# A change to a kernel

A Trainium2 kernel in raw Bass. Each change is traced through the code before it is run; then its result is given, and at the end why.

## The inputs

From the reference program:

~~~python
kernel_name = 'mk_gnn_resnorm_d1_gnn_r32_7b1ed2'
~~~

The reference program's inputs, by name, type and shape:

~~~text
x: float32 [50000, 160]
src: int32 [50000]
dst: int32 [50000]
edge_attr_16: float32 [50000, 16]
edge_attr_4: float32 [50000, 4]
node_vec1: float32 [50000, 1]
L0_gnn_Wfc1: float32 [16, 64]
L0_gnn_Wfc2: float32 [64, 192]
L0_gnn_Wsc0: float32 [64, 64]
L0_gnn_Wsc1: float32 [32, 32]
L0_gnn_Wl1_0: float32 [64, 64]
L0_gnn_Wl1_1: float32 [32, 32]
L0_gnn_Wl2_s: float32 [96, 64]
L0_gnn_Wl2_v: float32 [96, 32]
L0_gnn_Wa: float32 [96, 1]
~~~

## The kernel

This version passes the check below. Parts that the changes do not touch are left out, as marked.

~~~python
from contextlib import ExitStack
import concourse.bass as bass
from concourse import mybir
P = 128
F32 = mybir.dt.float32
I32 = mybir.dt.int32
ALU = mybir.AluOpType
ACT = mybir.ActivationFunctionType
AX_X = mybir.AxisListType.X
MUL0, MUL1 = 64, 32
VEC = 3 * MUL1
D = MUL0 + VEC
FC_IN, FC_H = 16, 64
HID = MUL0 + MUL1
BLOCK = 8
PAIRS = BLOCK // 2
QUAD = 4
GAT_RING = 3
FIRST = 3
GROUP = 4
RING = 4
X_RING = 6
REST = 6
EPS = 1e-5
XW = 1 + D
G_TURNED = MUL1
G_SPREAD = MUL1 + XW
G_Q = 0, G_SPREAD + MUL0 + 1
G_X1 = G_Q[0] + MUL1, G_Q[1] + MUL1
G_A = G_X1[0] + VEC, G_SPREAD + MUL0
G_X0 = G_A[0] + 1
GW = 2 * (G_X1[1] - G_X1[0])
GATE, CNT, LABEL = 0, 1 + D, 2 + D
SW = 2 + D
AW = 3 + D
RCNT, GRA = SW, SW + 1
HALF = 64
WP = 60
WC_ROWS = 3
WINDOW = WC_ROWS * WP
Y_A = MUL1
Y_C = Y_A + 1 + D
YW = Y_C + 1 + MUL0
W_H = 0
W_W = W_H + PAIRS * P
W_E0 = W_W + 2 * P
W_E1 = W_E0 + P
W_YA = W_E1 + P
W_Y1 = W_YA + MUL1 + 1 + MUL0
W_SA = W_Y1 + VEC + 1 + MUL0
W_SB = W_SA + P
WC = W_SB + P
LAST = D - P
def gnn_kernel(nc, turned, spread, x_g, src_t, dst_t, dst_rows, sh_t, ea_t, weights, out):
    NP = turned.shape[0]
    T = src_t.shape[1]
    NB = T // BLOCK
    NQ = T // 2
    NS = T // QUAD
    NG = NP // (P * GROUP)
    NT = NP // P
    EP = T * P
    BASE = EP + WINDOW
    ROWS = NP + P
    EARLY = -(-RING * GROUP * WINDOW // (BLOCK * P))
    FILL = max(f for f in range(1, 9) if ROWS // P % f == 0)
    CH = 4
    assert NB > 2 * FIRST and NG // RING > 2 and NG % 2 == 0 and T <= 512 and NT < CH * P
    inv8, inv32 = MUL0 ** -0.5, MUL1 ** -0.5
    inv96 = HID ** -0.5
    inv_fc = FC_H ** -0.5
    rows = nc.dram_tensor("rows", [BASE + ROWS, AW], F32, kind="Internal").ap()
    starts_dram = nc.dram_tensor("starts_dram", [CH * P], F32, kind="Internal").ap()
    with ExitStack() as ctx:
        def sb(name, shape, dt=F32):
            return ctx.enter_context(nc.sbuf_tensor(name, shape, dt))
        def sem(name):
            return ctx.enter_context(nc.semaphore(name))
        ps = ctx.enter_context(nc.psum_tensor("ps", [P, 8, 512], F32))
        wt = sb("wt", [P, WC])
# ... lines 81 to 90 left out
        eas = sb("eas", [P, NB, P])
# ... lines 92 to 114 left out
        g_same = sb("g_same", [P, P])
        g_junk = sb("g_junk", [P, P])
        g_later = sb("g_later", [P, 1])
        g_spare = sb("g_spare", [P, 1])
        g_moved = sb("g_moved", [P, 1])
        g_row = sb("g_row", [P, 1], I32)
        g_sum = sb("g_sum", [P, AW])
        g_label = sb("g_label", [P, ROWS // P])
        gat = sb("gat", [P, GAT_RING * 2, GW])
        sha = sb("sha", [P, 4, QUAD, 4])
        qprod = sb("qprod", [P, QUAD, 3, MUL1])
        t_sb = sb("t_sb", [P, 2, 3, 2, P])
        h_sb = sb("h_sb", [P, 2, 2, P])
        e_sb = sb("e_sb", [P, 2, 4 * P])
        mid = sb("mid", [P, 2, 2, 2, 2, P])
        z = sb("z", [P, 2, 2, 1 + D])
        msg = sb("msg", [P, BLOCK, AW])
        xin = sb("xin", [P, X_RING, GROUP, XW])
        win = sb("win", [P, RING, 2, WC_ROWS, AW])
# ... lines 134 to 149 left out
        def scratch(tile, first, dims, dt=F32):
            flat = tile[:].rearrange("p g k w -> p (g k w)")[:, first:first + dims[0] * dims[1]]
            return flat.bitcast(dt).rearrange("p (a b) -> p a b", b=dims[1])
        below = scratch(fin, 0, (CH, T))
        seq = scratch(res, 0, (2, T), I32)
        greater = scratch(res, 2 * T, (1, T)).squeeze(1)
        picked = scratch(res, 3 * T, (CH, P), I32)
        picked_below = scratch(res, 3 * T + CH * P, (CH, P))
        t_ps = ps[:, 0:2, 0:3 * P].rearrange("p k (c e) -> p k c e", e=P)
        h_ps = ps[:, 0:2, 3 * P:4 * P]
        e_ps = ps[:, 2:4, :]
        w_ps = ps[:, 4:6, :]
        y_ps = ps[:, 6:8, 0:YW]
        heads_ps = ps[:, 6:8, YW:YW + T // 2]
        wrong_ps = ps[0:1, 6, YW + T // 2:YW + T // 2 + 1]
        g_ps = ps[:, 7, 0:SW]
        xt_ps = ps[:, 0:2, :].rearrange("p c (k e) -> p (c k) e", e=P)
        agg_ps = [ps[:, n:n + 2, :].rearrange("p c (k e) -> p (c k) e", k=2) for n in (2, 6)]
        sca_ps = ps[:, 4, :].rearrange("p (k w) -> p k w", k=GROUP)
        scb_ps = ps[:, 5, 0:P].rearrange("p (k w) -> p k w", k=GROUP)
        srcs_in = sem("srcs_in")
        tables_in = sem("tables_in")
        rest_in = sem("rest_in")
        weights_in = sem("weights_in")
        order_in = sem("order_in")
# ... lines 175 to 214 left out
        t_out = sem("t_out")
        h_out = sem("h_out")
        e_ready = sem("e_ready")
        e_out = [sem(f"e_out{t}") for t in range(2)]
# ... lines 219 to 224 left out
        msg_ready = [sem(f"msg_ready{t}") for t in range(2)]
# ... lines 226 to 262 left out
        block = ctx.enter_context(nc.Block())
        def edge_steps(step, between={}):
            for d in range(NS + 3):
                step(d)
                if d in between:
                    between[d]()
        def alive(d, behind):
            return 0 <= d - behind < NS
        def node_steps(engine, step):
            for g in range(NG + 8):
                step(g // RING, g % RING)
        def group_alive(i, b, behind):
            return not isinstance(i, int) or 0 <= RING * i + b - behind < NG
        def group_has(i, b, behind):
            return not isinstance(i, int) or RING * i + b - behind >= 0
        def groups(i, b, behind=0):
            return RING * i + (b - behind + 1)
        def side(h):
            return slice(h * HALF, h * HALF + WP)
        def block_rows(ap, first):
            return ap[bass.ds(first * P, P), :]
        @block.sync
        def _(sp):
# ... lines 286 to 289 left out
            sp.dma_start(srcs[:], src_t).then_inc(srcs_in, 16)
            sp.dma_start(wt[:], weights).then_inc(weights_in, 16)
            sp.dma_start(ea_all[:, first[1]], ea_t[:, first[1]]).then_inc(weights_in, 16)
            sp.dma_start(sh_all[:, first[0]], sh_t[:, first[0]]).then_inc(tables_in, 16)
# ... lines 294 to 298 left out
            for n in range(2):
                sp.dma_start(seq[:, n, :], dst_rows[n:n + EP].rearrange("(p k) -> p k", p=P)
                             ).then_inc(order_in, 16)
            sp.wait_ge(gathered[BLOCK - 1], 16)
            sp.dma_start(sh_all[:, rest], sh_t[:, rest]).then_inc(rest_in, 16)
            for n in range(REST):
                part = slice((2 + (NB - 2) * n // REST) * P, (2 + (NB - 2) * (n + 1) // REST) * P)
                sp.dma_start(ea_all[:, part], ea_t[:, part]).then_inc(rest_in, 16)
            sp.wait_ge(pads_ready, 1)
            sp.dma_start(rows[EP:BASE, :].rearrange("(p c) w -> p (c w)", c=WC_ROWS),
                         pads[:].rearrange("p c w -> p (c w)")).then_inc(pads_out, 16)
            def store_messages(i):
                for half in range(2):
                    sp.wait_ge(msg_ready[1], PAIRS * i + (2 * half + 2))
                    sp.dma_start(
                        rows[bass.ds(i * (BLOCK * P) + half * (4 * P), 4 * P), :].rearrange(
                            "(p n) w -> p (n w)", n=4),
                        msg[:, 4 * half:4 * half + 4, :].rearrange("p n w -> p (n w)")
                    ).then_inc(messages_out[half], 16)
            store_messages(0)
            sp.wait_ge(starts_ready, 1)
            with nc.allow_non_contiguous_dma("one number of each tile of nodes, once"):
                sp.dma_start(starts_dram.rearrange("(c p o) -> p c o", p=P, o=1),
                             starts[:].unsqueeze(2)).then_inc(starts_out, 16)
            sp.wait_ge(starts_out, 16)
            sp.dma_start(start_row[:], starts_dram.rearrange("(o n) -> o n", o=1)
                         ).then_inc(starts_in, 16)
            def load_nodes(g):
                n = g % X_RING
                sp.dma_start(xin[:, n].rearrange("p k w -> p (k w)"), block_rows(x_g, g)
                             ).then_inc(x_in[n], 16)
# ... lines 330 to 348 left out
            with sp.If(is_general != 0):
                store_messages(NB - 1)
                for half in range(2):
                    sp.wait_ge(messages_out[half], 16 * NB)
                sp.wait_ge(pads_out, 16)
                sp.wait_ge(zeros_set, 2)
# ... lines 355 to 363 left out
                def load_tile(t):
                    sp.dma_start(g_msg[:], rows[bass.ds(t * P, P), :]).then_inc(g_loaded, 16)
                    sp.dma_start(g_dst[:], dst_rows[bass.ds(t * P, P)].partition_broadcast(P)
                                 ).then_inc(g_loaded, 16)
# ... lines 368 to 374 left out
            with sp.Else():
                for half in range(2):
                    sp.wait_ge(messages_out[half], 16 * EARLY)
                for b in range(RING):
                    load_windows(0, b)
                store_messages(NB - 1)
                for half in range(2):
                    sp.wait_ge(messages_out[half], 16 * NB)
                sp.wait_ge(pads_out, 16)
            def step(i, b):
                if group_alive(i, b, 0):
                    if group_has(i, b, RING):
                        load_windows(i, b)
                    if group_has(i, b, RING) and group_alive(i, b, RING - X_RING):
                        sp.wait_ge(pre_ready, groups(i, b, RING))
                        sp.wait_ge(ra_ready, groups(i, b, RING))
                        load_nodes(RING * (i - 1) + b + X_RING)
                if b % 2 == 1 and group_alive(i, b, 8):
                    sp.wait_ge(fin_ready, groups(i, b, 8))
                    sp.dma_start(block_rows(out, i * (RING // 2) + (b - 9) // 2),
                                 fin[:, b - 1:b + 1].rearrange("p g k w -> p (g k w)")
                                 ).then_inc(stored[b // 2], 16)
# ... lines 397 to 400 left out
        def _(pool):
            nc.gpsimd.memset(ident[:], 0.0).then_inc(consts_set, 1)
            nc.gpsimd.memset(msg[:, :, CNT], 1.0).then_inc(consts_ready, 1)
            nc.gpsimd.memset(ones[:], 1.0).then_inc(consts_ready, 1)
            nc.gpsimd.memset(eps[:], EPS).then_inc(consts_ready, 1)
# ... lines 406 to 410 left out
            def more_constants():
# ... lines 412 to 430 left out
                nc.gpsimd.affine_select(out=later_mask[:], in_=later_mask[:],
                                        compare_op=ALU.is_gt, fill=0.0, base=0,
                                        pattern=[[1, P]], channel_multiplier=-1
                                        ).then_inc(mask_ready, 1)
            def step(d):
                if not alive(d, 0):
                    return
                for k in range(2):
                    slot = d % GAT_RING * 2 + k
                    if d >= GAT_RING:
                        pool.wait_ge(t_ready, 2 * (d - GAT_RING) + k + 1)
                    pool.sem_inc(gather_go, 1)
                    for t, of, first in ((0, turned, G_TURNED), (1, spread, G_SPREAD)):
                        tile = QUAD * d + 2 * k + t
                        pool.indirect_dma_start(
                            out=gat[:, slot, first:first + of.shape[1]], out_offset=None, in_=of,
                            in_offset=bass.IndirectOffsetOnAxis(ap=srcs[:, tile:tile + 1], axis=0)
                        ).then_inc(gathered[2 * slot + t], 16)
            def find_windows():
                pool.wait_ge(at_tile_i_ready, 1)
                for c in range(CH):
                    pool.indirect_dma_start(
                        out=picked[:, c, :], out_offset=None,
                        in_=dst_rows.rearrange("(t p) -> t p", p=P),
                        in_offset=bass.IndirectOffsetOnAxis(ap=at_tile_i[:, c:c + 1], axis=0)
                    ).then_inc(picked_in, 16)
            edge_steps(step, {0: more_constants, 3: find_windows})
            pool.wait_ge(prepared, 1)
            with pool.If(pool.value_load(general_i[0:1, 0:1], min_val=0, max_val=1) != 0):
                with pool.Fori(0, T) as t:
# ... lines 461 to 463 left out
                    pool.indirect_dma_start(
                        out=rows, out_offset=bass.IndirectOffsetOnAxis(ap=g_row[:, 0:1], axis=0),
                        in_=g_sum[:], in_offset=None, compute_op=ALU.add).then_inc(g_added, 16)
            def step(i, b):
                b0, b3 = b % 2, (b - 3) % 2
                if group_alive(i, b, 0):
                    n = (RING * i + b) % X_RING
                    pool.wait_ge(x_in[n], 16 * ((RING * i + b) // X_RING + 1))
                    if group_has(i, b, 2):
                        pool.wait_ge(xt_ready, groups(i, b, 2))
                    nc.gpsimd.tensor_tensor(
                        xa[:, b0, GROUP, :].rearrange("p (k w) -> p k w", k=GROUP),
                        xin[:, n, :, 1 + P:XW],
                        xin[:, n, :, 0:1].broadcast_to([P, GROUP, LAST]), ALU.mult)
                    nc.gpsimd.tensor_tensor(
                        xa[:, b0, 0:GROUP, :], xin[:, n, :, 1:1 + P],
                        xin[:, n, :, 0:1].broadcast_to([P, GROUP, P]), ALU.mult
                    ).then_inc(xa_ready, 1)
                    pool.wait_ge(win_in[b], 16 * GROUP * (i + 1))
                    if group_has(i, b, 2):
                        pool.wait_ge(hot_ready, groups(i, b, 2))
                    nc.gpsimd.tensor_tensor(
                        lab[:, b0], win[:, b, :, :, LABEL],
                        tile_base[:, bass.ds((RING * i + b) * 2, 2)].unsqueeze(2)
                        .broadcast_to([P, 2, WC_ROWS]), ALU.subtract).then_inc(lab_ready, 1)
                if group_alive(i, b, 3):
                    slot = (b - 3) % RING
                    pool.wait_ge(agg_ready, groups(i, b, 3))
                    pool.wait_ge(pre_ready, groups(i, b, 3))
                    if group_has(i, b, 3 + RING):
                        pool.wait_ge(fin_ready, groups(i, b, 3 + RING))
                    nc.gpsimd.tensor_tensor(res[:, slot], agg[:, b3], pre[:, b3], ALU.add
                                            ).then_inc(res_ready, 1)
            node_steps(pool, step)
        @block.tensor
        def _(pe):
            pe.wait_ge(weights_in, 32)
            pe.wait_ge(consts_ready, 4)
            pe.wait_ge(wy_ready, 8)
            def turn(q, k):
                p = 2 * q + k
                row = q % 2 * 2 + k
                if p >= 2:
                    pe.wait_ge(h_out, p - 1)
                    pe.wait_ge(t_out, p - 1)
                nc.tensor.matmul(h_ps[:, k], wt[:, W_H + row * P:W_H + (row + 1) * P],
                                 eas[:, q // 2, :], start=True, stop=True)
                pe.wait_ge(q_ready, q + 1)
                slot = q % GAT_RING * 2 + k
                nc.tensor.transpose(t_ps[:, k, 0, :], gat[:, slot, G_X0:G_X0 + P], ident[:])
                for t in range(2):
                    last = nc.tensor.transpose(t_ps[:, k, 1 + t, :],
                                               gat[:, slot, G_Q[t]:G_Q[t] + P], ident[:])
                last.then_inc(t_ready, 1)
            def weigh(q):
                b = q % 2
                pe.wait_ge(t_out, 2 * q + 2)
                if q >= 1:
                    for t in range(2):
                        pe.wait_ge(e_out[t], q)
                for t in range(2):
                    nc.tensor.matmul(e_ps[:, t, 2 * P:4 * P], wt[:, W_E1:W_E1 + P],
                                     t_sb[:, b, 1 + t].rearrange("p k e -> p (k e)"),
                                     start=True, stop=True)
                for t in range(2):
                    half = slice(t * MUL0, (t + 1) * MUL0)
                    last = nc.tensor.matmul(e_ps[:, t, 0:2 * P], wt[half, W_E0:W_E0 + P],
                                            t_sb[half, b, 0].rearrange("p k e -> p (k e)"),
                                            start=True, stop=True)
                last.then_inc(e_ready, 1)
                pe.wait_ge(h_out, 2 * q + 2)
                if q >= 1:
                    for t in range(2):
                        pe.wait_ge(mid_ready[t], q)
                for c in range(2):
                    w = W_W + c * P
                    for t in range(2):
                        half = slice(t * FC_H, (t + 1) * FC_H)
                        last = nc.tensor.matmul(w_ps[:, t, 2 * c * P:2 * (c + 1) * P],
                                                wt[half, w:w + P],
                                                h_sb[half, b].rearrange("p k e -> p (k e)"),
                                                start=True, stop=True)
                last.then_inc(w_ready, 1)
            def combine(q, k):
                p = 2 * q + k
                if p == 0:
                    pe.wait_ge(heads_out, 2)
                for t in range(2):
                    pe.wait_ge(mid_ready[t], q + 1)
                    if p >= 1:
                        pe.wait_ge(msg_ready[t], p)
                    nc.tensor.matmul(y_ps[:, t, 0:W_Y1 - W_YA], mid[:, q % 2, t, 0, k, :],
                                     wy[:, 0:W_Y1 - W_YA], start=True, stop=True)
                    nc.tensor.matmul(y_ps[:, t, W_Y1 - W_YA:YW], mid[:, q % 2, t, 1, k, :],
                                     wy[:, W_Y1 - W_YA:W_SA - W_YA],
                                     start=True, stop=True).then_inc(y_ready[t], 1)
            def step(d):
                if alive(d, 3):
                    combine(d - 3, 0)
                if alive(d, 0):
                    for k in range(2):
                        turn(d, k)
                if alive(d, 3):
                    combine(d - 3, 1)
                if alive(d, 1):
                    weigh(d - 1)
            def spread_heads():
                pe.wait_ge(heads_ready, 1)
                for n in range(2):
                    last = nc.tensor.matmul(heads_ps[:, n, :], ones[0:1, :],
                                            heads[:, n * (T // 2):(n + 1) * (T // 2)],
                                            start=True, stop=True)
                last.then_inc(heads_spread, 1)
                pe.wait_ge(wrong_ready, 1)
                nc.tensor.matmul(wrong_ps, wrong[:], ones[:, 0:1], start=True,
                                 stop=True).then_inc(wrong_summed, 1)
            def wait_rest():
                pe.wait_ge(rest_in, 16 + 16 * REST)
            edge_steps(step, {1: spread_heads, 3: wait_rest})
            pe.wait_ge(prepared, 1)
            with pe.If(pe.value_load(general_i[0:1, 0:1], min_val=0, max_val=1) != 0):
                with pe.Fori(0, T) as t:
                    pe.wait_ge(g_same_ready, t + 1)
                    nc.tensor.matmul(g_ps, g_same[:], g_msg[:, 0:SW], start=True,
                                     stop=True).then_inc(g_summed, 1)
            def step(i, b):
                if group_alive(i, b, 0):
                    if group_has(i, b, 1):
                        pe.wait_ge(xt_out, groups(i, b, 1))
                    pe.wait_ge(xa_ready, groups(i, b))
                    for k in range(GROUP + 1):
                        last = nc.tensor.transpose(xt_ps[:, k, :], xa[:, b % 2, k, :], ident[:])
                    last.then_inc(xt_ready, 1)
                if group_alive(i, b, 1):
                    b1 = (b - 1) % 2
                    pe.wait_ge(hot_ready, groups(i, b, 1))
                    if group_has(i, b, 3):
                        pe.wait_ge(agg_ready, groups(i, b, 3))
                    for k in range(2):
                        for c in range(WC_ROWS):
                            for h in range(2):
                                last = nc.tensor.matmul(
                                    agg_ps[b1][:, 2 * h + k, 0:SW], hot[side(h), b1, k, c, :],
                                    win[side(h), (b - 1) % RING, k, c, 0:SW],
                                    start=c == 0, stop=c == WC_ROWS - 1)
                    last.then_inc(agg_done, 1)
                    pe.wait_ge(xt_out, groups(i, b, 1))
                    if group_has(i, b, 2):
                        pe.wait_ge(pre_ready, groups(i, b, 2))
                    for k in range(GROUP):
                        nc.tensor.matmul(sca_ps[:, k, :], xt[:, b1, k, :],
                                         wy[:, W_SA - W_YA:W_SB - W_YA], start=True, stop=True)
                    last = nc.tensor.matmul(scb_ps.rearrange("p k w -> p (k w)"),
                                            xt[:, b1, GROUP, :],
                                            wy[:, W_SB - W_YA:WC - W_YA], start=True, stop=True)
                    last.then_inc(sc_ready, 1)
            for t in range(2):
                pe.wait_ge(msg_ready[t], NQ)
            node_steps(pe, step)
        @block.scalar
        def _(act):
            act.wait_ge(consts_ready, 4)
            nc.scalar.activation(std[:, 0, 0:1], eps[:], ACT.Silu).then_inc(table_ready, 1)
            def take_turned(q, k):
                p, b = 2 * q + k, q % 2
                act.wait_ge(t_ready, p + 1)
                if q >= 2:
                    act.wait_ge(w_ready, q - 1)
                    act.wait_ge(e_ready, q - 1)
                nc.scalar.activation(h_sb[:, b, k, :], h_ps[:, k], ACT.Silu,
                                     scale=FC_IN ** -0.5).then_inc(h_out, 1)
                nc.scalar.activation(t_sb[:, b, :, k, :], t_ps[:, k], ACT.Copy).then_inc(t_out, 1)
            def take_second(q, k):
                p = 2 * q + k
                for t in range(2):
                    act.wait_ge(y_ready[t], p + 1)
                    if p >= 2:
                        act.wait_ge(msg_ready[t], p - 1)
                    nc.scalar.activation(z[:, k, t, 0:1 + MUL0], y_ps[:, t, Y_C:YW],
                                         ACT.Copy).then_inc(zc_ready[t], 1)
            def step(d):
                if alive(d, 3):
                    take_second(d - 3, 0)
                if alive(d, 0):
                    for k in range(2):
                        take_turned(d, k)
                if alive(d, 3):
                    take_second(d - 3, 1)
                if alive(d, 1):
                    q = d - 1
                    act.wait_ge(e_ready, q + 1)
                    for t in range(2):
                        if q >= 1:
                            act.wait_ge(mid_ready[t], q)
                        nc.scalar.activation(e_sb[:, t, :], e_ps[:, t], ACT.Copy
                                             ).then_inc(e_out[t], 1)
            edge_steps(step)
            def step(i, b):
                b0, b1 = b % 2, (b - 1) % 2
                if group_alive(i, b, 5):
                    past = (b - 5) % RING
                    act.wait_ge(stats_ready, groups(i, b, 5))
                    if group_has(i, b, 5 + RING):
                        act.wait_ge(rstd_ready, groups(i, b, 5 + RING))
                    else:
                        act.wait_ge(table_ready, 1)
                    nc.scalar.activation(std[:, past], stats[:, past, :, 2], ACT.Sqrt,
                                         scale=1.0 / D, bias=eps[:, 0:1]).then_inc(std_ready, 1)
                if group_alive(i, b, 0):
                    act.wait_ge(xt_ready, groups(i, b))
                    if group_has(i, b, 2):
                        act.wait_ge(sc_ready, groups(i, b, 2))
                    nc.scalar.activation(xt[:, b0, 0:GROUP].rearrange("p k e -> p (k e)"),
                                         ps[:, 0, :], ACT.Copy)
                    nc.scalar.activation(xt[:, b0, GROUP], xt_ps[:, GROUP, :], ACT.Copy
                                         ).then_inc(xt_out, 1)
                if group_alive(i, b, 2):
                    act.wait_ge(coef_ready, groups(i, b, 2))
                    if group_has(i, b, 4):
                        act.wait_ge(res_ready, groups(i, b, 4))
                    for k in range(GROUP):
                        last = nc.scalar.activation(agg[:, b0, k, :], agg_ps[b0][:, k, 1:1 + D],
                                                    ACT.Copy, scale=coef[:, b0, k:k + 1])
                    last.then_inc(agg_ready, 1)
                if group_alive(i, b, 5):
                    act.wait_ge(shift_ready, groups(i, b, 5))
                    if past % 2 == 0 and group_has(i, b, 5 + RING):
                        act.wait_ge(stored[past // 2], 16 * (i + (b - 5 - past) // RING))
                    for k in range(GROUP):
                        last = nc.scalar.activation(fin[:, past, k, :], res[:, past, k, :],
                                                    ACT.Identity, bias=shift[:, past, k:k + 1],
                                                    scale=rstd[:, past, k:k + 1])
                    last.then_inc(fin_ready, 1)
            node_steps(act, step)
        @block.vector
        def _(dve):
            dve.wait_ge(weights_in, 32)
            nc.vector.tensor_scalar(wy[:, 0:W_Y1 - W_YA], wt[:, W_YA:W_Y1], inv_fc * inv8 * inv96,
                                    None, ALU.mult).then_inc(wy_ready, 1)
            nc.vector.tensor_scalar(wy[0:MUL1, W_Y1 - W_YA:W_SA - W_YA], wt[0:MUL1, W_Y1:W_SA],
                                    inv_fc * inv32 * inv96 * 3 ** -0.5, None,
                                    ALU.mult).then_inc(wy_ready, 1)
            for m in range(3):
                part = slice((m + 1) * MUL1, (m + 2) * MUL1)
                nc.vector.tensor_scalar(wy[part, W_Y1 - W_YA:W_SA - W_YA], wt[part, W_Y1:W_SA],
                                        inv_fc * inv32 * inv96, None,
                                        ALU.mult).then_inc(wy_ready, 1)
            nc.vector.tensor_scalar(wy[0:MUL0, W_SA - W_YA:W_SB - W_YA], wt[0:MUL0, W_SA:W_SB],
                                    inv8, None, ALU.mult).then_inc(wy_ready, 1)
            nc.vector.tensor_scalar(wy[MUL0:P, W_SA - W_YA:W_SB - W_YA], wt[MUL0:P, W_SA:W_SB],
                                    inv32, None, ALU.mult).then_inc(wy_ready, 1)
            nc.vector.tensor_scalar(wy[:, W_SB - W_YA:WC - W_YA], wt[:, W_SB:WC], inv32,
                                    None, ALU.mult).then_inc(wy_ready, 1)
            dve.wait_ge(tables_in, 32)
            nc.vector.tensor_copy(dsts[:], dsts_i[:]).then_inc(dsts_ready, 1)
            dve.wait_ge(consts_ready, 4)
            dve.wait_ge(dsts_ready, 1)
            def slots(q):
                return slice(q % GAT_RING * 2, q % GAT_RING * 2 + 2)
            def prepare(q):
                ring = q % 4
                for n in range(QUAD):
                    dve.wait_ge(gathered[q % GAT_RING * QUAD + n], 16 * (q // GAT_RING + 1))
                if q >= 4:
                    dve.wait_ge(msg_ready[1], 2 * (q - 4) + 2)
                step = G_A[1] - G_A[0]
                a = gat[:, slots(q), G_A[0]:G_A[0] + 2 * step].rearrange(
                    "p k (t w) -> p k t w", t=2)[:, :, :, 0:1]
                nc.vector.tensor_tensor(
                    sha[:, ring].rearrange("p (k t) m -> p k t m", t=2),
                    shs[:, QUAD * q:QUAD * (q + 1), :].rearrange("p (k t) m -> p k t m", t=2),
                    a.broadcast_to([P, 2, 2, 4]), ALU.mult).then_inc(sha_ready, 1)
                tiles = gat[:, slots(q), :].rearrange("p k (t w) -> p (k t) w", t=2)
                if q >= 1:
                    dve.wait_ge(q_ready, q)
                dve.wait_ge(sha_ready, q + 1)
                nc.vector.tensor_tensor(
                    qprod[:],
                    tiles[:, :, G_X1[0]:G_X1[0] + VEC].rearrange("p t (m u) -> p t m u", m=3),
                    sha[:, ring, :, 1:4].unsqueeze(3).broadcast_to([P, QUAD, 3, MUL1]),
                    ALU.mult).then_inc(qprod_ready, 1)
                dve.wait_ge(qprod_ready, q + 1)
                nc.vector.tensor_reduce(tiles[:, :, G_Q[0]:G_Q[0] + MUL1],
                                        qprod[:].rearrange("p t m u -> p t u m"), AX_X,
                                        ALU.add).then_inc(q_ready, 1)
            def multiply(q, t):
                dve.wait_ge(w_ready, q + 1)
                dve.wait_ge(e_out[t], q + 1)
                if q >= 2:
                    dve.wait_ge(y_ready[t], 2 * (q - 2) + 2)
                nc.vector.tensor_tensor(
                    mid[:, q % 2, t].rearrange("p c k e -> p (c k e)"), w_ps[:, t], e_sb[:, t],
                    ALU.mult).then_inc(mid_ready[t], 1)
            def label(q):
                half = slice(q % 2 * QUAD, (q % 2 + 1) * QUAD)
                if q >= 2:
                    dve.wait_ge(messages_out[q % 2], 16 * (q // 2))
                nc.vector.tensor_copy(msg[:, half, LABEL], dsts[:, QUAD * q:QUAD * (q + 1)]
                                      ).then_inc(label_ready, 1)
            def finish(q, k):
                p, ring = 2 * q + k, q % 4
                for t in range(2):
                    n = 2 * k + t
                    dve.wait_ge(zc_ready[t], p + 1)
                    if p >= 2:
                        dve.wait_ge(msg_ready[t], p - 1)
                    nc.vector.tensor_tensor(
                        z[:, k, t, 1 + MUL0:].rearrange("p (m v) -> p m v", m=3),
                        y_ps[:, t, 0:MUL1].unsqueeze(1).broadcast_to([P, 3, MUL1]),
                        sha[:, ring, n, 1:4].unsqueeze(2).broadcast_to([P, 3, MUL1]),
                        ALU.mult).then_inc(zb_ready[t], 1)
                    dve.wait_ge(zb_ready[t], p + 1)
                    nc.vector.scalar_tensor_tensor(
                        out=msg[:, q % 2 * QUAD + n, 0:1 + D], in0=y_ps[:, t, Y_A:Y_C],
                        scalar=sha[:, ring, n, 0:1], in1=z[:, k, t, :],
                        op0=ALU.mult, op1=ALU.add).then_inc(msg_ready[t], 1)
            def step(d):
                if alive(d, 2):
                    multiply(d - 2, 0)
                if alive(d, 3):
                    label(d - 3)
                    finish(d - 3, 0)
                if alive(d, 2):
                    multiply(d - 2, 1)
                if alive(d, 3):
                    finish(d - 3, 1)
                if alive(d, -1):
                    prepare(d + 1)
            def prepare_order():
                dve.wait_ge(order_in, 48)
                nc.vector.tensor_copy(heads[:], heads_i[:]).then_inc(heads_ready, 1)
                nc.vector.tensor_tensor(greater, seq[:, 0, :], seq[:, 1, :],
                                        ALU.is_gt).then_inc(greater_ready, 1)
                dve.wait_ge(iotas_set, 7)
                for ap in (column, tile_base, bound, node_base, g_label, g_spare):
                    nc.vector.tensor_copy(ap[:], ap[:].bitcast(I32)).then_inc(iotas_ready, 1)
                dve.wait_ge(greater_ready, 1)
                nc.vector.tensor_reduce(wrong[:], greater, AX_X, ALU.add
                                        ).then_inc(wrong_ready, 1)
            def prepare_tiles():
                dve.wait_ge(heads_spread, 1)
                dve.wait_ge(wrong_summed, 1)
# ... lines 806 to 821 left out
                nc.vector.tensor_copy(at_tile_i[:], at_tile[:]).then_inc(at_tile_i_ready, 1)
            def clear():
                nc.vector.memset(zeros[:], 0.0).then_inc(zeros_set, 1)
                nc.vector.memset(g_sum[:], 0.0).then_inc(zeros_set, 1)
            def prepare_starts():
                dve.wait_ge(picked_in, 16 * CH)
                nc.vector.tensor_tensor(picked_below, picked,
                                        bound[:].unsqueeze(2).broadcast_to([P, CH, P]),
                                        ALU.is_lt).then_inc(picked_below_ready, 1)
                dve.wait_ge(picked_below_ready, 1)
                nc.vector.tensor_reduce(in_tile[:], picked_below, AX_X, ALU.add
                                        ).then_inc(in_tile_ready, 1)
                dve.wait_ge(in_tile_ready, 1)
                nc.vector.scalar_tensor_tensor(out=starts[:], in0=at_tile[:], scalar=float(P),
                                               in1=in_tile[:], op0=ALU.mult, op1=ALU.add
                                               ).then_inc(starts_ready, 1)
# ... lines 838 to 853 left out
                nc.vector.tensor_tensor(moved_start[:], node_base[:], start_row[:, 0:NT],
                                        ALU.subtract).then_inc(moved_start_ready, 1)
                dve.wait_ge(general_ready, 1)
                nc.vector.tensor_copy(general_i[:], general[:])
                dve.wait_ge(moved_start_ready, 1)
                nc.vector.scalar_tensor_tensor(out=start_i[:], in0=moved_start[:],
                                               scalar=general[:, 0:1],
                                               in1=start_row[:, 0:NT], op0=ALU.mult, op1=ALU.add
                                               ).then_inc(prepared, 1)
            def wait_rest():
                dve.wait_ge(rest_in, 16 + 16 * REST)
            prepare(0)
            edge_steps(step, {0: prepare_order, 1: prepare_tiles, 2: wait_rest, 3: clear,
                              4: prepare_starts, 6: prepare_flag})
            dve.wait_ge(prepared, 1)
            with dve.If(dve.value_load(general_i[0:1, 0:1], min_val=0, max_val=1) != 0):
                dve.wait_ge(mask_ready, 1)
                dve.wait_ge(zeros_set, 2)
                with dve.Fori(0, T) as t:
                    dve.wait_ge(g_loaded, 32 * t + 32)
                    nc.vector.tensor_scalar(g_same[:], g_dst[:], g_msg[:, LABEL:AW], None,
                                            ALU.is_equal).then_inc(g_same_ready, 1)
# ... lines 876 to 893 left out
            def take_stats(b, c):
                return nc.vector.bn_stats(
                    stats[:, b, 2 * c:2 * c + 2, :].rearrange("p k n -> p (k n)"),
                    res[:, b, 2 * c:2 * c + 2, :].rearrange("p k w -> p w k"))
            def step(i, b):
                b0, past = b % 2, (b - 5) % RING
                if group_alive(i, b, 2):
                    nodes = (RING * i + b - 2) % X_RING
                    g = groups(i, b, 2)
                    dve.wait_ge(agg_done, g)
                    nc.vector.tensor_scalar(cnt[:, b0], agg_ps[b0][:, :, CNT], 1.0, None,
                                            ALU.max).then_inc(cnt_ready, 1)
                    dve.wait_ge(sc_ready, g)
                    if group_has(i, b, 4):
                        dve.wait_ge(res_ready, groups(i, b, 4))
                    for sc, n, w in ((sca_ps, 0, P), (scb_ps, P, LAST)):
                        last = nc.vector.tensor_tensor(
                            pre[:, b0, :, n:n + w], sc, xin[:, nodes, :, 1 + n:1 + n + w],
                            ALU.add)
                    last.then_inc(pre_ready, 1)
                    dve.wait_ge(cnt_ready, g)
                    nc.vector.reciprocal(agg_ps[b0][:, :, RCNT], cnt[:, b0]
                                         ).then_inc(rcnt_ready, 1)
                if group_alive(i, b, 4):
                    dve.wait_ge(res_ready, groups(i, b, 4))
                    if group_has(i, b, 4 + RING):
                        dve.wait_ge(shift_ready, groups(i, b, 4 + RING))
                    take_stats(b, 0)
                if group_alive(i, b, 2):
                    dve.wait_ge(rcnt_ready, g)
                    nc.vector.tensor_tensor(ra[:, b0], agg_ps[b0][:, :, RCNT], xin[:, nodes, :, 0],
                                            ALU.mult).then_inc(ra_ready, 1)
                if group_alive(i, b, 4):
                    take_stats(b, 1).then_inc(stats_ready, 1)
                if group_alive(i, b, 2):
                    dve.wait_ge(ra_ready, g)
                    nc.vector.tensor_tensor(agg_ps[b0][:, :, GRA], agg_ps[b0][:, :, GATE],
                                            ra[:, b0], ALU.mult).then_inc(gra_ready, 1)
                if group_alive(i, b, 5):
                    dve.wait_ge(std_ready, groups(i, b, 5))
                    if group_has(i, b, 5 + RING):
                        dve.wait_ge(fin_ready, groups(i, b, 5 + RING))
                    nc.vector.reciprocal(rstd[:, past], std[:, past]).then_inc(rstd_ready, 1)
                if group_alive(i, b, 2):
                    dve.wait_ge(gra_ready, g)
                    nc.vector.tensor_tensor(coef[:, b0], agg_ps[b0][:, :, GRA], ra[:, b0],
                                            ALU.mult).then_inc(coef_ready, 1)
                if group_alive(i, b, 0):
                    dve.wait_ge(lab_ready, groups(i, b))
                    if group_has(i, b, 2):
                        dve.wait_ge(agg_done, groups(i, b, 2))
                    nc.vector.tensor_tensor(
                        hot[:, b0].rearrange("p k c e -> p (k c) e"),
                        column[:].unsqueeze(1).broadcast_to([P, 2 * WC_ROWS, P]),
                        lab[:, b0].rearrange("p k c -> p (k c)").unsqueeze(2)
                        .broadcast_to([P, 2 * WC_ROWS, P]), ALU.is_equal).then_inc(hot_ready, 1)
                if group_alive(i, b, 5):
                    dve.wait_ge(rstd_ready, groups(i, b, 5))
                    nc.vector.scalar_tensor_tensor(
                        out=shift[:, past], in0=stats[:, past, :, 1], scalar=-1.0,
                        in1=rstd[:, past], op0=ALU.mult, op1=ALU.mult
                    ).then_inc(shift_ready, 1)
            node_steps(dve, step)
def pack_weights(np, Wfc1, Wfc2, Wsc0, Wsc1, Wl1_0, Wl1_1, Wl2_s, Wl2_v, Wa):
    w = np.zeros((P, WC), np.float32)
    for pair in range(PAIRS):
        for s in range(2):
            row = (2 * pair + s) * FC_IN
            col = W_H + pair * P + s * FC_H
            w[row:row + FC_IN, col:col + FC_H] = Wfc1
    for s in range(2):
        half = slice(s * MUL0, (s + 1) * MUL0)
        rows = slice(s * FC_H, (s + 1) * FC_H)
        w[rows, W_W:W_W + P] = Wfc2[:, 0:P]
        col = W_W + P
        w[rows, col:col + MUL1] = Wfc2[:, P + MUL1:]
        for m in range(3):
            w[rows, col + (m + 1) * MUL1:col + (m + 2) * MUL1] = Wfc2[:, P:P + MUL1]
        for c in range(2):
            w[half, W_E0 + c * MUL0:W_E0 + (c + 1) * MUL0] = Wl1_0
    w[MUL0:P, W_YA:W_YA + MUL1] = Wl2_v[:MUL0]
    w[0:MUL0, W_YA + MUL1] = Wa[:MUL0, 0]
    w[0:MUL0, W_YA + MUL1 + 1:W_Y1] = Wl2_s[:MUL0]
    for m in range(3):
        part = slice((m + 1) * MUL1, (m + 2) * MUL1)
        w[part, W_E1 + part.start:W_E1 + part.stop] = Wl1_1
        w[part, W_Y1 + m * MUL1:W_Y1 + (m + 1) * MUL1] = Wl2_v[MUL0:]
    w[0:MUL1, W_E1:W_E1 + MUL1] = Wl1_1
    w[0:MUL1, W_Y1 + VEC] = Wa[MUL0:, 0]
    w[0:MUL1, W_Y1 + VEC + 1:W_SA] = Wl2_s[MUL0:]
    w[0:MUL0, W_SA:W_SA + MUL0] = Wsc0
    for n in range(2):
        part = slice(MUL0 + n * MUL1, MUL0 + (n + 1) * MUL1)
        w[part, W_SA + part.start:W_SA + part.stop] = Wsc1
    for n in range(4):
        part = slice(n * MUL1, (n + 1) * MUL1)
        w[part, W_SB + part.start:W_SB + part.stop] = Wsc1
    return w
def by_component(v):
    return v.reshape(-1, MUL1, 3).transpose(0, 2, 1).reshape(-1, VEC)
def unpack(out):
    out = out.reshape(-1, P, 2 * GROUP, D).transpose(0, 2, 1, 3).reshape(-1, D).copy()
    out[:, MUL0:] = out[:, MUL0:].reshape(-1, 3, MUL1).transpose(0, 2, 1).reshape(-1, VEC)
    return out
def kernel(x, src, dst, edge_attr_16, edge_attr_4, node_vec1, **weights):
    import numpy as np
    import concourse.bacc as bacc
    from concourse.bass_utils import run_bass_kernel_spmd
    x, src, dst, ea, sh, a = (np.asarray(v) for v in
                              (x, src, dst, edge_attr_16, edge_attr_4, node_vec1))
    named = {k.removeprefix("L0_gnn_"): np.asarray(v) for k, v in weights.items()}
    N, E = x.shape[0], src.shape[0]
    NP = (N // (2 * GROUP * P) + 1) * 2 * GROUP * P
    T = -(-E // (BLOCK * P)) * BLOCK
    EP = T * P
    def rows(v, n, fill=0):
        return np.concatenate([v, np.full((n - v.shape[0],) + v.shape[1:], fill, v.dtype)])
    def tiles(v):
        v = v.reshape(T // 4, P, 4, -1).transpose(1, 0, 2, 3)
        return np.ascontiguousarray(v).reshape(P, -1)
    def by_group(v, n):
        return np.ascontiguousarray(v.reshape(-1, n, P, v.shape[1]).transpose(0, 2, 1, 3)
                                    ).reshape(v.shape[0] // n, -1)
    dst_p = rows(dst, EP, NP - 1)
    x0, x1 = x[:, :MUL0], by_component(x[:, MUL0:])
    gap = np.zeros((N, MUL1), x.dtype)
    arrays = {
        "turned": rows(np.concatenate([x1, a, x0], 1), NP),
        "spread": rows(np.concatenate([x0, a, gap, x1], 1), NP),
        "x_g": by_group(rows(np.concatenate([a, x0, x1], 1), NP), GROUP),
        "src_t": tiles(rows(src, EP)),
        "dst_t": tiles(dst_p),
        "dst_rows": rows(dst, EP + P, NP - 1),
        "sh_t": tiles(rows(sh, EP)),
        "ea_t": np.ascontiguousarray(
            rows(ea, EP).reshape(T // BLOCK, 2, P, 4, FC_IN).transpose(1, 3, 4, 0, 2)
        ).reshape(P, T // BLOCK * P),
        "weights": pack_weights(np, **named),
    }
    nc = bacc.Bacc("TRN2", target_bir_lowering=False, num_devices=1)
    args = [nc.dram_tensor(name, v.shape, mybir.dt.from_np(v.dtype), kind="ExternalInput").ap()
            for name, v in arrays.items()]
    out = nc.dram_tensor("out", (NP // (2 * GROUP), 2 * GROUP * D), F32, kind="ExternalOutput").ap()
    gnn_kernel(nc, *args, out)
    r = run_bass_kernel_spmd(nc, [arrays], core_ids=[0])
    return unpack(r.results[0]["out"])[:N]
~~~

## The check

Each version is built for the chip and then run in the instruction-level simulator with its race detector on. The run must end, and the outputs must be finite and agree with the reference within bounds. A version can fail by a data race, a semaphore race, a deadlock, NaN or inf, wrong values, a read of memory that it has not written, or a refusal by the build. The simulator fills memory that was never written with NaN and refuses most reads of bytes that still belong to an earlier tile. The race detector takes semaphore waits and drains, with what follows from them, as order. Queue order serves between TensorE's matmuls and transposes, except in the row-tile case below; on another engine it does not order a compute instruction's write after an earlier compute instruction's read, whatever the distance. It also counts as data races, when nothing orders them, two engines on one PSUM bank and 32-partition quadrant, reads included; two matmuls from different row tiles of one tiling mode into one bank and quadrant; and two Pool instructions in which different Q7 cores both read or both write the same 16 partitions, the cores being counted from each operand's start partition. A wait on an engine's compute instruction covers its earlier compute instructions. Most reads of SBUF or PSUM bytes last written under another tensor's name are refused, padding included.

## Change 1, to the kernel above

~~~diff
--- before.py
+++ after.py
@@ -15,7 +15,9 @@
 BLOCK = 8
 PAIRS = BLOCK // 2
 QUAD = 4
-GAT_RING = 3
+GAT_RING = 4
+SHA_RING = 6
+AHEAD = 2
 FIRST = 3
 GROUP = 4
 RING = 4
@@ -42,7 +44,7 @@
 Y_C = Y_A + 1 + D
 YW = Y_C + 1 + MUL0
 W_H = 0
-W_W = W_H + PAIRS * P
+W_W = W_H + 2 * P
 W_E0 = W_W + 2 * P
 W_E1 = W_E0 + P
 W_YA = W_E1 + P
@@ -121,7 +123,7 @@
         g_sum = sb("g_sum", [P, AW])
         g_label = sb("g_label", [P, ROWS // P])
         gat = sb("gat", [P, GAT_RING * 2, GW])
-        sha = sb("sha", [P, 4, QUAD, 4])
+        sha = sb("sha", [P, SHA_RING, QUAD, 4])
         qprod = sb("qprod", [P, QUAD, 3, MUL1])
         t_sb = sb("t_sb", [P, 2, 3, 2, P])
         h_sb = sb("h_sb", [P, 2, 2, P])
@@ -159,7 +161,7 @@
         h_ps = ps[:, 0:2, 3 * P:4 * P]
         e_ps = ps[:, 2:4, :]
         w_ps = ps[:, 4:6, :]
-        y_ps = ps[:, 6:8, 0:YW]
+        y_ps = [ps[:, n:n + 2, 0:YW] for n in (2, 6)]
         heads_ps = ps[:, 6:8, YW:YW + T // 2]
         wrong_ps = ps[0:1, 6, YW + T // 2:YW + T // 2 + 1]
         g_ps = ps[:, 7, 0:SW]
@@ -500,14 +502,16 @@
             pe.wait_ge(weights_in, 32)
             pe.wait_ge(consts_ready, 4)
             pe.wait_ge(wy_ready, 8)
+            def first_layer(q):
+                if q >= 1:
+                    pe.wait_ge(h_out, 2 * q)
+                    pe.wait_ge(t_out, 2 * q)
+                for k in range(2):
+                    half = slice(k * 4 * FC_IN, (k + 1) * 4 * FC_IN)
+                    w = W_H + q % 2 * P
+                    nc.tensor.matmul(h_ps[:, k], wt[half, w:w + P], eas[half, q // 2, :],
+                                     start=True, stop=True)
             def turn(q, k):
-                p = 2 * q + k
-                row = q % 2 * 2 + k
-                if p >= 2:
-                    pe.wait_ge(h_out, p - 1)
-                    pe.wait_ge(t_out, p - 1)
-                nc.tensor.matmul(h_ps[:, k], wt[:, W_H + row * P:W_H + (row + 1) * P],
-                                 eas[:, q // 2, :], start=True, stop=True)
                 pe.wait_ge(q_ready, q + 1)
                 slot = q % GAT_RING * 2 + k
                 nc.tensor.transpose(t_ps[:, k, 0, :], gat[:, slot, G_X0:G_X0 + P], ident[:])
@@ -518,10 +522,11 @@
             def weigh(q):
                 b = q % 2
                 pe.wait_ge(t_out, 2 * q + 2)
-                if q >= 1:
-                    for t in range(2):
+                for t in range(2):
+                    if q >= 2:
+                        pe.wait_ge(msg_ready[t], 2 * (q - 2) + 1)
+                    if q >= 1:
                         pe.wait_ge(e_out[t], q)
-                for t in range(2):
                     nc.tensor.matmul(e_ps[:, t, 2 * P:4 * P], wt[:, W_E1:W_E1 + P],
                                      t_sb[:, b, 1 + t].rearrange("p k e -> p (k e)"),
                                      start=True, stop=True)
@@ -545,26 +550,28 @@
                                                 start=True, stop=True)
                 last.then_inc(w_ready, 1)
             def combine(q, k):
-                p = 2 * q + k
-                if p == 0:
+                p, y = 2 * q + k, y_ps[k]
+                if p == 1:
                     pe.wait_ge(heads_out, 2)
                 for t in range(2):
                     pe.wait_ge(mid_ready[t], q + 1)
-                    if p >= 1:
-                        pe.wait_ge(msg_ready[t], p)
-                    nc.tensor.matmul(y_ps[:, t, 0:W_Y1 - W_YA], mid[:, q % 2, t, 0, k, :],
+                    if k == 0:
+                        pe.wait_ge(e_out[t], min(q + 2, NS))
+                    if q >= 1:
+                        pe.wait_ge(msg_ready[t], p - 1)
+                    nc.tensor.matmul(y[:, t, 0:W_Y1 - W_YA], mid[:, q % 2, t, 0, k, :],
                                      wy[:, 0:W_Y1 - W_YA], start=True, stop=True)
-                    nc.tensor.matmul(y_ps[:, t, W_Y1 - W_YA:YW], mid[:, q % 2, t, 1, k, :],
+                    nc.tensor.matmul(y[:, t, W_Y1 - W_YA:YW], mid[:, q % 2, t, 1, k, :],
                                      wy[:, W_Y1 - W_YA:W_SA - W_YA],
                                      start=True, stop=True).then_inc(y_ready[t], 1)
             def step(d):
-                if alive(d, 3):
-                    combine(d - 3, 0)
                 if alive(d, 0):
-                    for k in range(2):
+                    first_layer(d)
+                for k in range(2):
+                    if alive(d, 0):
                         turn(d, k)
-                if alive(d, 3):
-                    combine(d - 3, 1)
+                    if alive(d, 3):
+                        combine(d - 3, k)
                 if alive(d, 1):
                     weigh(d - 1)
             def spread_heads():
@@ -639,16 +646,14 @@
                     act.wait_ge(y_ready[t], p + 1)
                     if p >= 2:
                         act.wait_ge(msg_ready[t], p - 1)
-                    nc.scalar.activation(z[:, k, t, 0:1 + MUL0], y_ps[:, t, Y_C:YW],
+                    nc.scalar.activation(z[:, k, t, 0:1 + MUL0], y_ps[k][:, t, Y_C:YW],
                                          ACT.Copy).then_inc(zc_ready[t], 1)
             def step(d):
-                if alive(d, 3):
-                    take_second(d - 3, 0)
-                if alive(d, 0):
-                    for k in range(2):
+                for k in range(2):
+                    if alive(d, 0):
                         take_turned(d, k)
-                if alive(d, 3):
-                    take_second(d - 3, 1)
+                    if alive(d, 3):
+                        take_second(d - 3, k)
                 if alive(d, 1):
                     q = d - 1
                     act.wait_ge(e_ready, q + 1)
@@ -721,11 +726,13 @@
             def slots(q):
                 return slice(q % GAT_RING * 2, q % GAT_RING * 2 + 2)
             def prepare(q):
-                ring = q % 4
+                ring = q % SHA_RING
+                if q == 2 * BLOCK // QUAD:
+                    dve.wait_ge(rest_in, 16 + 16 * REST)
                 for n in range(QUAD):
                     dve.wait_ge(gathered[q % GAT_RING * QUAD + n], 16 * (q // GAT_RING + 1))
-                if q >= 4:
-                    dve.wait_ge(msg_ready[1], 2 * (q - 4) + 2)
+                if q >= SHA_RING:
+                    dve.wait_ge(msg_ready[1], 2 * (q - SHA_RING) + 2)
                 step = G_A[1] - G_A[0]
                 a = gat[:, slots(q), G_A[0]:G_A[0] + 2 * step].rearrange(
                     "p k (t w) -> p k t w", t=2)[:, :, :, 0:1]
@@ -761,7 +768,7 @@
                 nc.vector.tensor_copy(msg[:, half, LABEL], dsts[:, QUAD * q:QUAD * (q + 1)]
                                       ).then_inc(label_ready, 1)
             def finish(q, k):
-                p, ring = 2 * q + k, q % 4
+                p, ring, y = 2 * q + k, q % SHA_RING, y_ps[k]
                 for t in range(2):
                     n = 2 * k + t
                     dve.wait_ge(zc_ready[t], p + 1)
@@ -769,12 +776,12 @@
                         dve.wait_ge(msg_ready[t], p - 1)
                     nc.vector.tensor_tensor(
                         z[:, k, t, 1 + MUL0:].rearrange("p (m v) -> p m v", m=3),
-                        y_ps[:, t, 0:MUL1].unsqueeze(1).broadcast_to([P, 3, MUL1]),
+                        y[:, t, 0:MUL1].unsqueeze(1).broadcast_to([P, 3, MUL1]),
                         sha[:, ring, n, 1:4].unsqueeze(2).broadcast_to([P, 3, MUL1]),
                         ALU.mult).then_inc(zb_ready[t], 1)
                     dve.wait_ge(zb_ready[t], p + 1)
                     nc.vector.scalar_tensor_tensor(
-                        out=msg[:, q % 2 * QUAD + n, 0:1 + D], in0=y_ps[:, t, Y_A:Y_C],
+                        out=msg[:, q % 2 * QUAD + n, 0:1 + D], in0=y[:, t, Y_A:Y_C],
                         scalar=sha[:, ring, n, 0:1], in1=z[:, k, t, :],
                         op0=ALU.mult, op1=ALU.add).then_inc(msg_ready[t], 1)
             def step(d):
@@ -787,8 +794,8 @@
                     multiply(d - 2, 1)
                 if alive(d, 3):
                     finish(d - 3, 1)
-                if alive(d, -1):
-                    prepare(d + 1)
+                if alive(d, -AHEAD):
+                    prepare(d + AHEAD)
             def prepare_order():
                 dve.wait_ge(order_in, 48)
                 nc.vector.tensor_copy(heads[:], heads_i[:]).then_inc(heads_ready, 1)
@@ -860,10 +867,9 @@
                                                scalar=general[:, 0:1],
                                                in1=start_row[:, 0:NT], op0=ALU.mult, op1=ALU.add
                                                ).then_inc(prepared, 1)
-            def wait_rest():
-                dve.wait_ge(rest_in, 16 + 16 * REST)
-            prepare(0)
-            edge_steps(step, {0: prepare_order, 1: prepare_tiles, 2: wait_rest, 3: clear,
+            for q in range(AHEAD):
+                prepare(q)
+            edge_steps(step, {0: prepare_order, 1: prepare_tiles, 2: clear,
                               4: prepare_starts, 6: prepare_flag})
             dve.wait_ge(prepared, 1)
             with dve.If(dve.value_load(general_i[0:1, 0:1], min_val=0, max_val=1) != 0):
@@ -956,11 +962,12 @@
             node_steps(dve, step)
 def pack_weights(np, Wfc1, Wfc2, Wsc0, Wsc1, Wl1_0, Wl1_1, Wl2_s, Wl2_v, Wa):
     w = np.zeros((P, WC), np.float32)
-    for pair in range(PAIRS):
-        for s in range(2):
-            row = (2 * pair + s) * FC_IN
-            col = W_H + pair * P + s * FC_H
-            w[row:row + FC_IN, col:col + FC_H] = Wfc1
+    for k in range(2):
+        for q in range(2):
+            for s in range(2):
+                row = ((k * 2 + q) * 2 + s) * FC_IN
+                col = W_H + q * P + s * FC_H
+                w[row:row + FC_IN, col:col + FC_H] = Wfc1
     for s in range(2):
         half = slice(s * MUL0, (s + 1) * MUL0)
         rows = slice(s * FC_H, (s + 1) * FC_H)
@@ -1026,7 +1033,7 @@
         "dst_rows": rows(dst, EP + P, NP - 1),
         "sh_t": tiles(rows(sh, EP)),
         "ea_t": np.ascontiguousarray(
-            rows(ea, EP).reshape(T // BLOCK, 2, P, 4, FC_IN).transpose(1, 3, 4, 0, 2)
+            rows(ea, EP).reshape(T // BLOCK, 2, P, 2, 2, FC_IN).transpose(3, 1, 4, 5, 0, 2)
         ).reshape(P, T // BLOCK * P),
         "weights": pack_weights(np, **named),
     }
~~~

### Trace

1. The hunks, in order.
 - Constants: `GAT_RING` 3→4, new `SHA_RING = 6` and `AHEAD = 2`, `W_H` region four columns-of-P→two.
 - `sha` has 6 slots, and `y_ps` becomes a list over banks 2,3 and 6,7.
 - PE: `first_layer` split from `turn`, with K=64 halves. `weigh` gains a `msg_ready` wait. `combine` has new waits, and the step order changes.
 - ACT: `take_second` reads `y_ps[k]`, and the order changes.
 - DVE: the `rest_in` wait moves into `prepare`, the `sha` ring changes, `finish` uses `y`, `prepare` runs two ahead, and `clear` moves from 3 to 2.
 - Host: the packing of `Wfc1` and `ea_t`.

2. Do the packed rows agree? `ea_t` reshapes to (NB, q, P, k, t, f) and transposes to (k, q, t, f, NB, P), giving row ((2k+q)·2+t)·16+f. `pack_weights` uses `((k * 2 + q) * 2 + s) * FC_IN`, column `W_H + q * P + s * FC_H`. For k=1, q=1, s=0, both give rows 96–111, and the columns start at 128. `first_layer` takes `half` 64–127 and column `q % 2 * P`. The other 32 rows of the half hold zero weights there. An edge is quad·512+4p+2k+t, which is the order in `tiles`. Values agree.

3. Are the half-height matmuls legal and in order? Both operands start at partition 0 or 64. k=0 writes bank 0 and k=1 bank 1, so no bank sees two row tiles. Transposes in those banks use all rows and other columns. In `weigh`, half t writes bank 2+t or 4+t only. The Trainium skill's page on PSUM names different row tiles in one bank × quadrant as the collision; none arises.

4. Banks 0 and 1 against ACT: `first_layer(q)` waits `h_out` and `t_out` at 2q. For q=1 that is 2 and 2, so both pairs of quad 0 have been read. `turn(1, k)` then writes with no wait on ACT of its own, and the earlier wait covers both k. For q=0 nothing was there. ACT reads bank 0 after `t_ready` 2q+1 and bank 1 after 2q+2, while PE writes only the other bank or later ones. `h_ps` is earlier on PE than the transposes that signal, so it is covered.

5. Banks 2 and 3 now hold both e and y[0]. Can `combine(q,0)` overwrite e? At step d=q+3, the last `weigh` was of quad q+1 in step d-1. Its copy brings `e_out[t]` to q+2, the amount waited. At q=0 it is 2. At q=NS-1 only NS copies exist, and `min(q + 2, NS)` gives NS. The previous y[0], pair p-2, is read out at `msg_ready[t]` = p-1: for q=1, p=2, value 1. `finish` waits `zc_ready`, so ACT's read is behind it too.

6. Can `weigh(q)` overwrite y[0]? It follows `combine(q-2, 0)`, pair 2(q-2), which is done at `msg_ready[t]` = 2(q-2)+1. That is the wait, for both t before the K=64 loop. For q=0 and 1 no combine came before, since the first is in step 3 and weigh(2) follows it in that step. ACT's copy of e needs `e_ready` after that, so ACT and DVE never meet in bank 2 or 3. Inside a pair DVE reads after `zc_ready`. The question closes on that pair of waits.

7. Banks 6 and 7: `combine(q,1)` waits p-1, for p=3 value 2, pair 1 read out. Heads and `wrong_ps` sit in banks 6,7, and p=1 is the first y there. `heads_out` 2 is waited at p==1, the same wait that formerly stood at p==0. The readers are in left-out lines of `prepare_tiles`. `agg_ps` reuses banks 2,3,6,7 after `msg_ready[t]` ≥ NQ, which covers the last y and, through `mid_ready` and `e_out`, the last e.

8. Does the coupling deadlock? Take step d=5.
 - PE: `first_layer(5)` waits 10 on `t_out`, given by ACT step 4. `combine(2,0)` waits `e_out` 4, the copy of quad 3 at the end of ACT step 4. That copy waits `mid_ready` 3, multiply(2) in DVE step 4, which needs weigh(2), PE step 3.
 - PE `weigh(4)` waits `msg_ready` 5, finish(2,0) in DVE step 5. That needs take_second(2,0), ACT step 5, placed after take_turned(5,0), whose transpose is before combine(2,0) on PE.
 - `mid_ready` 4 needs multiply(3,1), after finish(2,0) on DVE; its y_ready 4 is combine(1,1) in PE step 4.
 - ACT's take_turned(5,·) waits w_ready 4 and e_ready 4, weigh(3), PE step 4. Every edge goes backwards.

9. Gathers: quad q waits `t_ready` 2(q-4)+k+1, for q=4 values 1 and 2, which are the transposes of the same slot. Those wait `q_ready`, so DVE's reads and its write of G_Q are behind too. `gathered` indices reach 15; its list is in left-out lines (kernel), so its length cannot be read. DVE waits 16·(q//4+1), for q=4 value 32 on indices 0–3. `gathered[BLOCK - 1]` is still quad 1, before any second use.

10. Does starting two ahead block? prepare(0), prepare(1), then step 0's prepare(2) need gathers 0–2 on Pool. `more_constants` lies between 0 and 1, and formerly prepare(1) also preceded `prepare_order`, so a dependency there would be no new one; its lines are partly left out. prepare(3), step 1, needs gather 3, which precedes `find_windows`. prepare(4), step 2, needs gather 4 after `find_windows`, whose `at_tile_i_ready` comes from `prepare_tiles`, after DVE step 1. `prepare_tiles` needs PE's `spread_heads` after PE step 1, which needs only prepared quads 0 and 1. It closes.

11. `rest_in`: the first `sh` part is in left-out lines. The ea parts begin at block 2, and the former DVE wait stood before prepare(4); `2 * BLOCK // QUAD` is 4, so the same quad is guarded. SP sends these after gather 1 without waiting for DVE. PE still waits after step 3, before first_layer(4) reads block 2.

12. `sha`: prepare(q) waits 2(q-6)+2, for q=6 value 2, the finish of quad 0. At step d it writes quad d+2 after finish(d-3), so live quads d-2…d+2 take five of six slots. `qprod` keeps its `q_ready` wait. The range covers 2…NS-1 after the two prologue calls.

13. `clear` moved earlier writes `zeros` and `g_sum`, read only after `zeros_set` 2. Space: gat +2·516·4 = 4128 bytes, sha +128, wt −1024, so +3232; the total cannot be formed from the printed lines.

14. Nothing fails in the printed lines. The riskiest new access is y[0] sharing banks 2,3 with e, closed by `pe.wait_ge(e_out[t], min(q + 2, NS))` one way and `pe.wait_ge(msg_ready[t], 2 * (q - 2) + 1)` the other. What remains is the unseen allocation of `gathered` and the space. The forecast is a pass.

Verdict before the run: it passes the check (chance of passing: 90 in 100).

### Result

The version passed the check. It also gave the right result on a Trainium2 chip.

## Why change 1 passed

A near version failed with a data race:

~~~text
PsumBankConflict: PSUM bank conflict (core 0): PE WRITE(ps) and the earlier Activation READ(ps) both use PSUM bank 2, partitions 0-31, and nothing orders them: the earlier instruction is Activation instruction #974 and engine PE is only synchronized with Activation instructions through #973.
Prior Instruction I-16149 : ACT Activation wait:S[msg_ready0]>=191 out=[dt.float32@z_set:[[644, 128], [1, 65]]] in=[dt.float32@ps_set+1217:[[4096, 128], [1, 65]], 0, 1, 0] func=ActivationFunctionType.Copy  update:S[zc_ready0]++1
[cut]
~~~

From that version to this one:

~~~diff
--- before.py
+++ after.py
@@ -558,5 +558,5 @@
                     if k == 0:
                         pe.wait_ge(e_out[t], min(q + 2, NS))
-                    elif q >= 1:
+                    if q >= 1:
                         pe.wait_ge(msg_ready[t], p - 1)
                     nc.tensor.matmul(y[:, t, 0:W_Y1 - W_YA], mid[:, q % 2, t, 0, k, :],
~~~

The riskiest place is the last `combine(q, 0)`, which writes y[0] into banks 2 and 3. `if q >= 1: pe.wait_ge(msg_ready[t], p - 1)` keeps it right: `finish` raises `msg_ready` after its own read and after `zc_ready`, so ACT's read is covered too.

With `elif`, k = 0 skipped that wait. On earlier trips other lines stand in: `weigh(q + 1)`, one step before `combine(q, 0)`, waits `msg_ready[t]` at 2(q-1)+1, which is p-1. At q = NS-1 no such `weigh` exists, and `min(q + 2, NS)` stops at the copy of quad NS-1. ACT issues that copy before `take_second(NS - 2, 0)`.

The message fits. The ACT read waits 191, so it is pair 192, quad 96, and ps+1217 is bank 2, column 193, `Y_C`. With NS = 98, inferred from this, the activations up to the last e copy number 1 + 98·4 + 96·4 + 98·2 = 973, and the read is #974. The PE write is cut from the message. It is likely pair 194, the last `combine(q, 0)`. The rule, that an unordered PE write and ACT read on one bank and quadrant conflict, stands in the message and in the Trainium skill's page on PSUM.

The trace in hindsight. The forecast was right. Step 5 decided it, with the wait at p-1 and its reach over ACT's read through `zc_ready`; it also recounted the cap at NS. Step 14 ranks `e_out` and the wait in `weigh` as the closing pair, while the near run shows that the last trip also needs the wait at p-1, which step 5 had named. Step 9 left the length of `gathered` open and step 13 the space total; the pass settles both. Steps 7, 10 and 11 rested partly on left-out lines (`prepare_tiles`, `more_constants`, the first `sh` part), and the pass bears them out.

To carry over. When two pipelined users come to share a PSUM bank, check the last trips separately: a capped count such as `min(q + 2, NS)`, or a wait inside a stage that has already ended, no longer orders the previous reader.
